# A change to a kernel

A Trainium2 kernel in raw Bass. Each change is traced through the code before it is run; then its result is given, and at the end why.

## The inputs

From the reference program:

~~~python
kernel_name = 'mk_dlrm_tower_d1_rec_r8_bd1ec0'
~~~

The reference program's inputs, by name, type and shape:

~~~text
dense_ctx: float32 [512, 16]
ids: int32 [512, 39]
tbl_0: float32 [125000, 16]
tbl_1: float32 [1000, 16]
tbl_2: float32 [125000, 16]
tbl_3: float32 [12500, 16]
tbl_4: float32 [12500, 16]
tbl_5: float32 [1250, 16]
tbl_6: float32 [1000, 16]
tbl_7: float32 [1000, 16]
tbl_8: float32 [12500, 16]
tbl_9: float32 [1250, 16]
tbl_10: float32 [125000, 16]
tbl_11: float32 [1250, 16]
tbl_12: float32 [125000, 16]
tbl_13: float32 [1250, 16]
tbl_14: float32 [1250, 16]
tbl_15: float32 [1000, 16]
tbl_16: float32 [125000, 16]
tbl_17: float32 [12500, 16]
tbl_18: float32 [12500, 16]
tbl_19: float32 [125000, 16]
tbl_20: float32 [1000, 16]
tbl_21: float32 [125000, 16]
tbl_22: float32 [1250, 16]
tbl_23: float32 [1250, 16]
tbl_24: float32 [1250, 16]
tbl_25: float32 [125000, 16]
tbl_26: float32 [125000, 16]
tbl_27: float32 [12500, 16]
tbl_28: float32 [1000, 16]
tbl_29: float32 [1000, 16]
tbl_30: float32 [1250, 16]
tbl_31: float32 [125000, 16]
tbl_32: float32 [1250, 16]
tbl_33: float32 [1000, 16]
tbl_34: float32 [1250, 16]
tbl_35: float32 [12500, 16]
tbl_36: float32 [1000, 16]
tbl_37: float32 [12500, 16]
tbl_38: float32 [12500, 16]
W_top1: float32 [272, 512]
b_top1: float32 [512]
W_top2: float32 [512, 256]
b_top2: float32 [256]
W_top3: float32 [256, 1]
L0_rec_w0: float32 [39, 39, 128]
L0_rec_w1: float32 [39, 64, 128]
L0_rec_w2: float32 [39, 64, 128]
L0_rec_b0: float32 [128]
L0_rec_b1: float32 [128]
L0_rec_b2: float32 [128]
~~~

## The kernel

This version passes the check below.

~~~python
from contextlib import ExitStack
import numpy as np
import concourse.bass as bass
from concourse import mybir
F32 = mybir.dt.float32
F32R = mybir.dt.float32r
I32 = mybir.dt.int32
ALU = mybir.AluOpType
ACT = mybir.ActivationFunctionType
AX_X = mybir.AxisListType.X
BATCH = 512
FIELDS = 39
DIM = 16
MAPS = 128
HALF = MAPS // 2
DENSE = 16
HID1, HID2 = 512, 256
P = 128
CHUNK_ROWS = 32
COLS = CHUNK_ROWS * DIM
CHUNKS = BATCH // CHUNK_ROWS
REP = 3
RF = REP * FIELDS
SLOTS = -(-CHUNK_ROWS // REP)
SLOT_ROWS = [min(REP, CHUNK_ROWS - REP * i) for i in range(SLOTS)]
STORED_ROWS = 64
SHIFTS = (FIELDS + 1) // 2
L0_TILES = -(-SHIFTS // REP)
L0_ROWS = [min(REP, SHIFTS - REP * j) * FIELDS for j in range(L0_TILES)]
L12_TILES = -(-FIELDS // 2)
L12_ROWS = [min(2, FIELDS - 2 * t) * HALF for t in range(L12_TILES)]
assert FIELDS + REP * (L0_TILES - 1) + REP - 1 <= STORED_ROWS and 2 * L12_TILES <= STORED_ROWS
GROUP = 2
L0_GROUPS = -(-L0_TILES // GROUP)
L12_GROUPS = L12_TILES // GROUP
GROUPS = L0_GROUPS + 2 * L12_GROUPS
PROLOGUE = L0_GROUPS + L12_GROUPS
PRODUCT_SLOTS = 8
assert GROUPS % PRODUCT_SLOTS == 0
L0_AT, L2_AT, L1_AT = 0, L0_GROUPS, L0_GROUPS + L12_GROUPS
PROLOGUE_AT = GROUPS - PROLOGUE
SPLIT = (1, 3, 5, 7)
SPLITS = 2 * len(SPLIT)
PART_SLOTS = 4
assert SPLITS % PART_SLOTS == 0
LOAD_TILES = 4
LOADS = L12_TILES // LOAD_TILES
def interaction_tower(nc, tables, ids, bases, x_select,
                      w0_upper, w0_lower, w1, w2, b0, b1, b2,
                      dense_t, w_top1, b_top1, w_top2, b_top2, w_top3, out):
    ctx = ExitStack()
    with ctx:
        def sb(name, shape, dt=F32):
            return ctx.enter_context(nc.sbuf_tensor(name, shape, dt))
        def bank(name):
            return ctx.enter_context(nc.psum_tensor(name, [P, COLS], F32))
        def sem(name):
            return ctx.enter_context(nc.semaphore(name))
        x_dram = nc.dram_tensor("x_dram", (CHUNKS, STORED_ROWS, COLS), F32, kind="Internal").ap()
        ids_sb = sb("ids_sb", [RF, CHUNKS * SLOTS], I32)
        bases_sb = sb("bases_sb", [RF, CHUNKS * SLOTS], I32)
        rows_sb = sb("rows_sb", [RF, CHUNKS * SLOTS], I32)
        x_sel = sb("x_sel", [RF, REP, RF])
        w0_sb = sb("w0_sb", [RF, L0_TILES, MAPS])
        w1_sb = sb("w1_sb", [P, L12_TILES, MAPS])
        w2_sb = sb("w2_sb", [P, L12_TILES, MAPS])
        w1_hi = sb("w1_hi", [P, len(SPLIT) * GROUP, MAPS], F32R)
        w1_lo = sb("w1_lo", [P, len(SPLIT) * GROUP, MAPS], F32R)
        w2_hi = sb("w2_hi", [P, len(SPLIT) * GROUP, MAPS], F32R)
        w2_lo = sb("w2_lo", [P, len(SPLIT) * GROUP, MAPS], F32R)
        bias_sb = sb("bias_sb", [P, 3])
        wt1_sb = sb("wt1_sb", [P, 2, HID1])
        wt1d_sb = sb("wt1d_sb", [DENSE, HID1])
        bt1_sb = sb("bt1_sb", [P, HID1 // P])
        wt2_sb = sb("wt2_sb", [P, HID1 // P, HID2])
        bt2_sb = sb("bt2_sb", [P, HID2 // P])
        wt3_sb = sb("wt3_sb", [P, HID2 // P])
        dense_sb = sb("dense_sb", [DENSE, BATCH])
        rows_now = sb("rows_now", [RF, SLOTS], I32)
        gathered = sb("gathered", [RF, SLOTS * DIM])
        x_rep = sb("x_rep", [RF, COLS])
        x_shifted = sb("x_shifted", [RF, L0_TILES, COLS])
        x_spread = sb("x_spread", [P, L12_TILES, COLS])
        products = sb("products", [P, PRODUCT_SLOTS, GROUP, COLS])
        parts_hi = sb("parts_hi", [P, PART_SLOTS, GROUP, COLS], F32R)
        parts_lo = sb("parts_lo", [P, PART_SLOTS, GROUP, COLS], F32R)
        x1 = sb("x1", [P, COLS])
        x2 = sb("x2", [P, COLS])
        direct0 = sb("direct0", [P, COLS])
        direct1 = sb("direct1", [P, COLS])
        direct2 = sb("direct2", [P, COLS])
        feats = sb("feats", [P, 2, BATCH])
        y_sb = sb("y_sb", [1, BATCH])
        w0l_sb = x_spread[0:RF, 0:2, :].rearrange("p a n -> p (a n)")[:, 0:L0_TILES * MAPS].rearrange(
            "p (j s) -> p j s", s=MAPS)
        hid1 = products[:, 0:2, :, :].rearrange("p a b n -> p (a b) n")
        hid2 = products[:, 2, :, :]
        x_bank = bank("x_bank")
        z0, z1, z2 = bank("z0"), bank("z1"), bank("z2")
        tower_banks = [bank(f"tower{n}") for n in range(4)]
        hid1_banks = tower_banks
        hid2_banks = [z0, z1]
        y_bank = z2
        ids_in = sem("ids_in")
        consts_in = sem("consts_in")
        w0_in = sem("w0_in")
        w12_in = sem("w12_in")
        tower_in = sem("tower_in")
        pool_waits = sem("pool_waits")
        rows_known = sem("rows_known")
        w0_ready = sem("w0_ready")
        w_hi_ready = sem("w_hi_ready")
        w_lo_ready = sem("w_lo_ready")
        rows_copied = sem("rows_copied")
        gathers_done = sem("gathers_done")
        x_selected = sem("x_selected")
        x_copied = sem("x_copied")
        x_stored = sem("x_stored")
        x_shifted_in = sem("x_shifted_in")
        x_spread_in = [sem(f"x_spread_in{q}") for q in range(LOADS)]
        products_made = sem("products_made")
        his_made = sem("his_made")
        los_made = sem("los_made")
        groups_used = sem("groups_used")
        z0_read = sem("z0_read")
        z1_read = sem("z1_read")
        z2_read = sem("z2_read")
        direct0_summed = sem("direct0_summed")
        direct1_summed = sem("direct1_summed")
        direct2_summed = sem("direct2_summed")
        tower_mm = sem("tower_mm")
        tower_act = sem("tower_act")
        stored = sem("stored")
        block = ctx.enter_context(nc.Block())
        def group(c, place):
            return GROUPS * (c + 1) - PROLOGUE_AT + place
        def split(c, rank):
            return SPLITS * (c + 1) - SPLITS // 2 + rank
        SPLIT_PLACES = [L2_AT + g for g in SPLIT] + [L1_AT + g for g in SPLIT]
        def since(count, semaphore, eng):
            if not isinstance(count, int) or count > 0:
                eng.wait_ge(semaphore, count)
        @block.sync
        def _(sp):
            sp.dma_start(ids_sb[:, :], ids).then_inc(ids_in, 16)
            sp.dma_start(bases_sb[:, :], bases).then_inc(ids_in, 16)
            sp.dma_start(x_sel[:, :, :], x_select).then_inc(consts_in, 16)
            sp.dma_start(w0_sb[:, :, :], w0_upper).then_inc(w0_in, 16)
            sp.dma_start(w0l_sb, w0_lower).then_inc(w0_in, 16)
            sp.dma_start(bias_sb[:, 0:1], b0).then_inc(consts_in, 16)
            sp.dma_start(bias_sb[:, 1:2], b1).then_inc(consts_in, 16)
            sp.dma_start(bias_sb[:, 2:3], b2).then_inc(consts_in, 16)
            whole = (L12_TILES - 1) * P
            for w_sb, w in ((w1_sb, w1), (w2_sb, w2)):
                sp.dma_start(w_sb[:, 0:L12_TILES - 1, :],
                             w[0:whole, :].rearrange("(t p) s -> p t s", p=P)).then_inc(w12_in, 16)
                sp.dma_start(w_sb[0:HALF, L12_TILES - 1, :], w[whole:whole + HALF, :]).then_inc(w12_in, 16)
            def store_x(c):
                sp.wait_ge(x_copied, c + 1)
                sp.dma_start(x_dram[c], x_rep[0:STORED_ROWS, :]).then_inc(x_stored, 16)
                sp.wait_ge(x_stored, 16 * (c + 1))
            def load_shifted(c):
                for r in range(REP):
                    tiles = len(range(r, SHIFTS, REP))
                    src = x_dram[c, r:r + FIELDS, :]
                    sp.dma_start(
                        x_shifted[r * FIELDS:(r + 1) * FIELDS, 0:tiles, :],
                        bass.AP(tensor=src.tensor, offset=src.offset,
                                ap=[[COLS, FIELDS], [REP * COLS, tiles], [1, COLS]])).then_inc(x_shifted_in, 16)
            def load_spread(c, q):
                t0 = q * LOAD_TILES
                for i in range(2):
                    src = x_dram[c, 2 * t0 + i:2 * (t0 + LOAD_TILES - 1) + i + 1:2, :]
                    sp.dma_start(x_spread[i * HALF:(i + 1) * HALF, t0:t0 + LOAD_TILES, :],
                                 src.partition_broadcast(HALF)).then_inc(x_spread_in[q], 16)
            store_x(0)
            load_shifted(0)
            sp.wait_ge(w0_ready, 1)
            for q in range(LOADS):
                load_spread(0, q)
            sp.dma_start(wt1_sb[:, :, :], w_top1[0:2 * P, :].rearrange("(a p) m -> p a m", p=P)).then_inc(tower_in, 16)
            sp.dma_start(wt1d_sb[:, :], w_top1[2 * P:2 * P + DENSE, :]).then_inc(tower_in, 16)
            sp.dma_start(wt2_sb[:, :, :], w_top2.rearrange("(a p) m -> p a m", p=P)).then_inc(tower_in, 16)
            sp.dma_start(bt1_sb[:, :], b_top1).then_inc(tower_in, 16)
            sp.dma_start(bt2_sb[:, :], b_top2).then_inc(tower_in, 16)
            sp.dma_start(wt3_sb[:, :], w_top3).then_inc(tower_in, 16)
            sp.dma_start(dense_sb[:, :], dense_t).then_inc(tower_in, 16)
            store_x(1)
            sp.wait_ge(products_made, L0_GROUPS)
            load_shifted(1)
            def turn(c, more):
                if more:
                    store_x(c + 2)
                    sp.wait_ge(products_made, group(c, L2_AT))
                    load_shifted(c + 2)
                for q in range(LOADS):
                    sp.wait_ge(products_made, group(c, L2_AT + (q + 1) * LOAD_TILES // GROUP))
                    load_spread(c + 1, q)
            with sp.Fori(0, CHUNKS - 2) as c:
                turn(c, True)
            turn(CHUNKS - 2, False)
            sp.wait_ge(tower_act, HID1 // P + HID2 // P + 1)
            sp.dma_start(out, y_sb[:, :]).then_inc(stored, 16)
            sp.wait_ge(stored, 16)
        @block.gpsimd
        def _(pool):
            def wait(semaphore, count):
                pool.wait_ge(semaphore, count)
                pool.sem_inc(pool_waits, 1)
            def gather(c):
                nc.gpsimd.tensor_copy(rows_now[:, :], rows_sb[:, bass.ds(c * SLOTS, SLOTS)]).then_inc(rows_copied, 1)
                wait(rows_copied, c + 1)
                for i in range(SLOTS):
                    n = SLOT_ROWS[i] * FIELDS
                    nc.gpsimd.indirect_dma_start(
                        out=gathered[0:n, i * DIM:(i + 1) * DIM], out_offset=None, in_=tables,
                        in_offset=bass.IndirectOffsetOnAxis(ap=rows_now[0:n, i:i + 1], axis=0),
                    ).then_inc(gathers_done, 16)
            wait(rows_known, 1)
            gather(0)
            with pool.Fori(1, CHUNKS) as c:
                wait(x_selected, c)
                gather(c)
        @block.scalar
        def _(act):
            def copy_x(c):
                act.wait_ge(x_selected, c + 1)
                if not isinstance(c, int) or c > 0:
                    act.wait_ge(products_made, group(c - 2, L2_AT) if not isinstance(c, int) or c > 1
                                else L0_GROUPS)
                    act.wait_ge(x_stored, 16 * c)
                nc.scalar.activation(x_rep[:, :], x_bank[0:RF, :], ACT.Copy).then_inc(x_copied, 1)
            def layer_out(z, z_made, z_read, x_next, x_used, direct, sums, bias_at):
                act.wait_ge(groups_used, z_made)
                since(x_used, products_made, act)
                bias = bias_sb[:, bias_at:bias_at + 1]
                nc.scalar.activation(x_next[0:HALF, :], z[0:HALF, :], ACT.Relu, bias=bias[0:HALF]).then_inc(z_read, 1)
                nc.scalar.activation(x_next[HALF:P, :], z[0:HALF, :], ACT.Relu, bias=bias[0:HALF]).then_inc(z_read, 1)
                act.wait_ge(*sums)
                nc.scalar.activation(direct[HALF:P, :], z[HALF:P, :], ACT.Relu, bias=bias[HALF:P]).then_inc(z_read, 1)
            def layer0_out(c):
                layer_out(z0, group(c, L2_AT) if not isinstance(c, int) or c >= 0 else L0_GROUPS, z0_read,
                          x1, group(c, 0) if not isinstance(c, int) or c >= 0 else 0,
                          direct0, (direct0_summed, c + 2), 0)
            def layer1_out(c):
                layer_out(z1, group(c, 0), z1_read, x2, group(c - 1, L1_AT), direct1, (direct1_summed, c + 1), 1)
            def layer2_out(c, at=L2_AT):
                act.wait_ge(groups_used, group(c, at + L12_GROUPS))
                act.wait_ge(direct2_summed, c + 1)
                nc.scalar.activation(direct2[:, :], z2[:, :], ACT.Relu, bias=bias_sb[:, 2:3]).then_inc(z2_read, 1)
            def high_part(c, rank, shift=0):
                place = SPLIT_PLACES[rank] - shift
                act.wait_ge(products_made, group(c, place) + 1)
                if rank >= PART_SLOTS:
                    if not isinstance(c, int) or c >= 0:
                        act.wait_ge(groups_used, group(c, SPLIT_PLACES[rank - PART_SLOTS]) + 1)
                else:
                    act.wait_ge(groups_used, group(c - 1, SPLIT_PLACES[rank + SPLITS - PART_SLOTS]) + 1)
                nc.scalar.activation(parts_hi[:, rank % PART_SLOTS, :, :], products[:, place % PRODUCT_SLOTS, :, :],
                                     ACT.Copy).then_inc(his_made, 1)
            act.sem_inc(z2_read, 1)
            act.wait_ge(consts_in, 4 * 16)
            copy_x(0)
            act.wait_ge(w12_in, 4 * 16)
            for w_sb, w_hi in ((w1_sb, w1_hi), (w2_sb, w2_hi)):
                for n, g in enumerate(SPLIT):
                    nc.scalar.activation(w_hi[:, GROUP * n:GROUP * (n + 1), :], w_sb[:, GROUP * g:GROUP * (g + 1), :],
                                         ACT.Copy).then_inc(w_hi_ready, 1)
            copy_x(1)
            layer0_out(-1)
            for rank in range(SPLITS // 2, SPLITS):
                high_part(-1, rank)
            def turn(c, more):
                layer1_out(c)
                if more:
                    copy_x(c + 2)
                for rank in range(SPLITS // 2):
                    high_part(c, rank)
                    if rank == 1:
                        layer0_out(c)
                for rank in range(SPLITS // 2, SPLITS):
                    high_part(c, rank)
                layer2_out(c)
            with act.Fori(0, CHUNKS - 2) as c:
                turn(c, True)
            turn(CHUNKS - 2, False)
            layer1_out(CHUNKS - 1)
            for rank in range(SPLITS // 2):
                high_part(CHUNKS - 1, rank, L2_AT)
            layer2_out(CHUNKS - 1, 0)
            act.wait_ge(tower_in, 7 * 16)
            for m in range(HID1 // P):
                act.wait_ge(tower_mm, m + 1)
                nc.scalar.activation(hid1[:, m, :], hid1_banks[m][:, :], ACT.Relu,
                                     bias=bt1_sb[:, m:m + 1]).then_inc(tower_act, 1)
            for m in range(HID2 // P):
                act.wait_ge(tower_mm, HID1 // P + m + 1)
                nc.scalar.activation(hid2[:, m, :], hid2_banks[m][:, :], ACT.Relu,
                                     bias=bt2_sb[:, m:m + 1]).then_inc(tower_act, 1)
            act.wait_ge(tower_mm, HID1 // P + HID2 // P + 1)
            nc.scalar.activation(y_sb[:, :], y_bank[0:1, :], ACT.Copy).then_inc(tower_act, 1)
        @block.vector
        def _(dve):
            dve.sem_inc(direct0_summed, 1)
            dve.sem_inc(direct1_summed, 1)
            dve.sem_inc(direct2_summed, 1)
            dve.wait_ge(ids_in, 2 * 16)
            nc.vector.tensor_tensor(rows_sb[:, :], ids_sb[:, :], bases_sb[:, :], ALU.add).then_inc(rows_known, 1)
            dve.wait_ge(w0_in, 2 * 16)
            nc.vector.tensor_tensor(w0_sb[:, :, :], w0_sb[:, :, :], w0l_sb, ALU.add).then_inc(w0_ready, 1)
            for k, (w_sb, w_hi, w_lo) in enumerate(((w1_sb, w1_hi, w1_lo), (w2_sb, w2_hi, w2_lo))):
                for n, g in enumerate(SPLIT):
                    dve.wait_ge(w_hi_ready, k * len(SPLIT) + n + 1)
                    part = slice(GROUP * n, GROUP * (n + 1))
                    nc.vector.tensor_tensor(w_lo[:, part, :], w_sb[:, GROUP * g:GROUP * (g + 1), :],
                                            w_hi[:, part, :].bitcast(F32), ALU.subtract).then_inc(w_lo_ready, 1)
            def multiply(c, place, tiles, spread, x):
                since(group(c, place) - PRODUCT_SLOTS + 1, groups_used, dve)
                n = spread.shape[0]
                nc.vector.tensor_tensor(products[0:n, place % PRODUCT_SLOTS, 0:tiles, :], spread,
                                        x[0:n, :].unsqueeze(1).to_broadcast([n, tiles, COLS]),
                                        ALU.mult).then_inc(products_made, 1)
            def layer0_products(c, at=L0_AT):
                dve.wait_ge(x_copied, c + 2)
                dve.wait_ge(x_shifted_in, 16 * REP * (c + 2))
                for g in range(L0_GROUPS):
                    t0, t1 = g * GROUP, min((g + 1) * GROUP, L0_TILES)
                    multiply(c, at + g, t1 - t0, x_shifted[0:min(L0_ROWS[t0:t1]), t0:t1, :], x_rep)
            def low_part(c, rank, shift=0):
                place = SPLIT_PLACES[rank] - shift
                dve.wait_ge(his_made, split(c, rank) + 1)
                nc.vector.tensor_tensor(parts_lo[:, rank % PART_SLOTS, :, :], products[:, place % PRODUCT_SLOTS, :, :],
                                        parts_hi[:, rank % PART_SLOTS, :, :].bitcast(F32),
                                        ALU.subtract).then_inc(los_made, 1)
            def layer_products(c, at, x, first_rank, loaded, shift, sums):
                for g in range(L12_GROUPS):
                    if loaded is not None and g % (LOAD_TILES // GROUP) == 0:
                        dve.wait_ge(x_spread_in[g * GROUP // LOAD_TILES], 2 * 16 * loaded)
                    multiply(c, at + g, GROUP, x_spread[:, g * GROUP:(g + 1) * GROUP, :], x)
                    if g - 1 in SPLIT:
                        low_part(c, first_rank + SPLIT.index(g - 1), shift)
                    if g in sums:
                        sums[g]()
            def layer1_products(c, sums):
                dve.wait_ge(z0_read, 3 * (c + 1) + 2)
                layer_products(c, L1_AT, x1, SPLITS // 2, c + 2, 0, sums)
            def layer2_products(c, sums, at=L2_AT):
                dve.wait_ge(z1_read, 3 * c + 2)
                layer_products(c, at, x2, 0, None, L2_AT - at, sums)
            def sum_direct(direct, to, half, c, summed):
                lo, n = (0, P) if half == 1 else (HALF, HALF)
                nc.vector.tensor_reduce(
                    feats[to:to + n, half, bass.ds(c * CHUNK_ROWS, CHUNK_ROWS)],
                    direct[lo:P, :].rearrange("p (b d) -> p b d", d=DIM), AX_X, ALU.add).then_inc(summed, 1)
            def sum0(c):
                dve.wait_ge(z0_read, 3 * c + 3)
                sum_direct(direct0, 0, 0, c, direct0_summed)
            def sum1(c):
                dve.wait_ge(z1_read, 3 * c + 3)
                sum_direct(direct1, HALF, 0, c, direct1_summed)
            def sum2(c):
                dve.wait_ge(z2_read, c + 2)
                sum_direct(direct2, 0, 1, c, direct2_summed)
            layer0_products(-1, PROLOGUE_AT)
            layer1_products(-1, {4: lambda: sum0(0)})
            with dve.Fori(0, CHUNKS - 1) as c:
                layer0_products(c)
                layer2_products(c, {2: lambda: sum1(c), L12_GROUPS - 1: lambda: sum0(c + 1)})
                layer1_products(c, {L12_GROUPS - 1: lambda: sum2(c)})
            layer2_products(CHUNKS - 1, {2: lambda: sum1(CHUNKS - 1)}, 0)
            sum2(CHUNKS - 1)
        @block.tensor
        def _(pe):
            def select_x(c):
                pe.wait_ge(gathers_done, 16 * SLOTS * (c + 1))
                since(c, x_copied, pe)
                cols = x_bank[0:RF, :].rearrange("p (b d) -> p b d", d=DIM)
                for r in range(REP):
                    k = sum(r < rows for rows in SLOT_ROWS)
                    n = SLOT_ROWS[k - 1] * FIELDS
                    last = nc.tensor.matmul(
                        cols[:, r:r + REP * (k - 1) + 1:REP, :], x_sel[0:n, r, :],
                        gathered[0:n, 0:k * DIM].rearrange("p (i d) -> p i d", d=DIM), start=True, stop=True)
                last.then_inc(x_selected, 1)
            def layer0(c, at=L0_AT, between=None):
                for g in range(L0_GROUPS):
                    pe.wait_ge(products_made, group(c, at + g) + 1)
                    for t in range(g * GROUP, min((g + 1) * GROUP, L0_TILES)):
                        n = L0_ROWS[t]
                        last = nc.tensor.matmul(z0[:, :], w0_sb[0:n, t, :],
                                                products[0:n, (at + g) % PRODUCT_SLOTS, t % GROUP, :],
                                                start=(t == 0), stop=(t == L0_TILES - 1))
                    last.then_inc(groups_used, 1)
                    if g == 1 and between is not None:
                        between()
            def layer(c, at, z, w, w_hi, w_lo, first_rank):
                for g in range(L12_GROUPS):
                    place = (at + g) % PRODUCT_SLOTS
                    if g in SPLIT:
                        n = SPLIT.index(g)
                        rank = first_rank + n
                        pe.wait_ge(los_made, split(c, rank) + 1)
                        for i in range(GROUP):
                            hi = parts_hi[:, rank % PART_SLOTS, i, :]
                            lo = parts_lo[:, rank % PART_SLOTS, i, :]
                            for a, b in ((w_hi, hi), (w_lo, hi), (w_hi, lo)):
                                last = nc.tensor.matmul(z[:, :], a[:, GROUP * n + i, :], b, start=False, stop=False)
                    else:
                        pe.wait_ge(products_made, group(c, at + g) + 1)
                        for t in range(g * GROUP, (g + 1) * GROUP):
                            n = L12_ROWS[t]
                            last = nc.tensor.matmul(z[:, :], w[0:n, t, :], products[0:n, place, t % GROUP, :],
                                                    start=(t == 0), stop=(t == L12_TILES - 1))
                    last.then_inc(groups_used, 1)
            def layer1(c):
                layer(c, L1_AT, z1, w1_sb, w1_hi, w1_lo, SPLITS // 2)
            def layer2(c, at=L2_AT):
                layer(c, at, z2, w2_sb, w2_hi, w2_lo, 0)
            pe.wait_ge(consts_in, 4 * 16)
            select_x(0)
            pe.wait_ge(w0_ready, 1)
            select_x(1)
            layer0(-1, PROLOGUE_AT)
            pe.wait_ge(w12_in, 4 * 16)
            pe.wait_ge(w_lo_ready, 2 * len(SPLIT))
            layer1(-1)
            def turn(c, more):
                pe.wait_ge(z0_read, 3 * (c + 1))
                layer0(c, L0_AT, (lambda: select_x(c + 2)) if more else None)
                pe.wait_ge(z2_read, c + 1)
                layer2(c)
                pe.wait_ge(z1_read, 3 * (c + 1))
                layer1(c)
            with pe.Fori(0, CHUNKS - 2) as c:
                turn(c, True)
            turn(CHUNKS - 2, False)
            pe.wait_ge(z2_read, CHUNKS)
            layer2(CHUNKS - 1, 0)
            pe.wait_ge(tower_in, 7 * 16)
            pe.wait_ge(direct0_summed, CHUNKS + 1)
            pe.wait_ge(direct1_summed, CHUNKS + 1)
            pe.wait_ge(z0_read, 3 * CHUNKS)
            pe.wait_ge(z1_read, 3 * CHUNKS)
            for m in range(HID1 // P):
                cols = slice(m * P, (m + 1) * P)
                nc.tensor.matmul(hid1_banks[m][:, :], wt1d_sb[:, cols], dense_sb[:, :], start=True, stop=False)
                nc.tensor.matmul(hid1_banks[m][:, :], wt1_sb[:, 0, cols], feats[:, 0, :], start=False, stop=False)
            pe.wait_ge(z2_read, CHUNKS + 1)
            pe.wait_ge(direct2_summed, CHUNKS + 1)
            for m in range(HID1 // P):
                cols = slice(m * P, (m + 1) * P)
                nc.tensor.matmul(hid1_banks[m][:, :], wt1_sb[:, 1, cols], feats[:, 1, :],
                                 start=False, stop=True).then_inc(tower_mm, 1)
            for a in range(HID1 // P):
                pe.wait_ge(tower_act, a + 1)
                for m in range(HID2 // P):
                    mm = nc.tensor.matmul(hid2_banks[m][:, :], wt2_sb[:, a, m * P:(m + 1) * P],
                                          hid1[:, a, :], start=(a == 0), stop=(a == HID1 // P - 1))
                    if a == HID1 // P - 1:
                        mm.then_inc(tower_mm, 1)
            for m in range(HID2 // P):
                pe.wait_ge(tower_act, HID1 // P + m + 1)
                mm = nc.tensor.matmul(y_bank[0:1, :], wt3_sb[:, m:m + 1], hid2[:, m, :],
                                      start=(m == 0), stop=(m == HID2 // P - 1))
            mm.then_inc(tower_mm, 1)
def kernel(**inputs):
    import concourse.bacc as bacc
    from concourse.bass_utils import run_bass_kernel_spmd
    def arr(name):
        return np.ascontiguousarray(inputs[name])
    tables = [arr(f"tbl_{f}") for f in range(FIELDS)]
    starts = np.cumsum([0] + [t.shape[0] for t in tables[:-1]]).astype(np.int32)
    ids = arr("ids").astype(np.int32)
    padded = np.zeros((CHUNKS, SLOTS * REP, FIELDS), np.int32)
    padded[:, :CHUNK_ROWS] = ids.reshape(CHUNKS, CHUNK_ROWS, FIELDS)
    ids_laid = np.ascontiguousarray(
        padded.reshape(CHUNKS, SLOTS, REP, FIELDS).transpose(2, 3, 0, 1).reshape(RF, CHUNKS * SLOTS))
    bases = np.ascontiguousarray(np.tile(starts, REP)[:, None] + np.zeros((RF, CHUNKS * SLOTS), np.int32))
    f = np.arange(FIELDS)
    x_select = np.zeros((RF, REP, RF), np.float32)
    for r in range(REP):
        for q in range(REP):
            x_select[r * FIELDS + f, r, q * FIELDS + f] = 1
    w0 = arr("L0_rec_w0")
    upper = np.zeros((L0_TILES * REP, FIELDS, MAPS), np.float32)
    lower = np.zeros_like(upper)
    for s in range(SHIFTS):
        upper[s] = w0[f, (f + s) % FIELDS]
        if s:
            lower[s] = w0[(f + s) % FIELDS, f]
    def tiled(w):
        return np.ascontiguousarray(w.reshape(L0_TILES, RF, MAPS).transpose(1, 0, 2))
    def column(name, parts):
        return np.ascontiguousarray(arr(name).reshape(parts, P).T)
    feeds = {
        "tables": np.concatenate(tables, axis=0),
        "ids": ids_laid,
        "bases": bases,
        "x_select": x_select,
        "w0_upper": tiled(upper),
        "w0_lower": tiled(lower),
        "w1": arr("L0_rec_w1").reshape(FIELDS * HALF, MAPS),
        "w2": arr("L0_rec_w2").reshape(FIELDS * HALF, MAPS),
        "b0": column("L0_rec_b0", 1),
        "b1": column("L0_rec_b1", 1),
        "b2": column("L0_rec_b2", 1),
        "dense_t": np.ascontiguousarray(arr("dense_ctx").T),
        "w_top1": arr("W_top1"),
        "b_top1": column("b_top1", HID1 // P),
        "w_top2": arr("W_top2"),
        "b_top2": column("b_top2", HID2 // P),
        "w_top3": column("W_top3", HID2 // P),
    }
    nc = bacc.Bacc("TRN2", target_bir_lowering=False, num_devices=1)
    args = [nc.dram_tensor(f"in_{k}", a.shape, mybir.dt.from_np(a.dtype), kind="ExternalInput").ap()
            for k, a in feeds.items()]
    args.append(nc.dram_tensor("out_y", (1, BATCH), F32, kind="ExternalOutput").ap())
    interaction_tower(nc, *args)
    r = run_bass_kernel_spmd(nc, [{f"in_{k}": a for k, a in feeds.items()}], core_ids=[0])
    return r.results[0]["out_y"].reshape(BATCH, 1)
~~~

## The check

Each version is built for the chip and then run in the instruction-level simulator with its race detector on. The run must end, and the outputs must be finite and agree with the reference within bounds. A version can fail by a data race, a semaphore race, a deadlock, NaN or inf, wrong values, a read of memory that it has not written, or a refusal by the build. The simulator fills memory that was never written with NaN and refuses most reads of bytes that still belong to an earlier tile.

## Change 1, to the kernel above

~~~diff
--- before.py
+++ after.py
@@ -39,8 +39,12 @@
 assert GROUPS % PRODUCT_SLOTS == 0
 L0_AT, L2_AT, L1_AT = 0, L0_GROUPS, L0_GROUPS + L12_GROUPS
 PROLOGUE_AT = GROUPS - PROLOGUE
-SPLIT = (1, 3, 5, 7)
+SPLIT = (1, 2, 4, 5, 7, 8)
+WHOLE = tuple(g for g in range(L12_GROUPS) if g not in SPLIT)
 SPLITS = 2 * len(SPLIT)
+VECTOR_LOWS = (2,)
+GATHERS_AFTER = {4: 2, 5: 2, 6: 1, 7: 2, 9: 2, 10: 1, 11: 1}
+assert sum(GATHERS_AFTER.values()) == SLOTS
 PART_SLOTS = 4
 assert SPLITS % PART_SLOTS == 0
 LOAD_TILES = 4
@@ -62,8 +66,8 @@
         rows_sb = sb("rows_sb", [RF, CHUNKS * SLOTS], I32)
         x_sel = sb("x_sel", [RF, REP, RF])
         w0_sb = sb("w0_sb", [RF, L0_TILES, MAPS])
-        w1_sb = sb("w1_sb", [P, L12_TILES, MAPS])
-        w2_sb = sb("w2_sb", [P, L12_TILES, MAPS])
+        w1_sb = sb("w1_sb", [P, len(WHOLE) * GROUP, MAPS])
+        w2_sb = sb("w2_sb", [P, len(WHOLE) * GROUP, MAPS])
         w1_hi = sb("w1_hi", [P, len(SPLIT) * GROUP, MAPS], F32R)
         w1_lo = sb("w1_lo", [P, len(SPLIT) * GROUP, MAPS], F32R)
         w2_hi = sb("w2_hi", [P, len(SPLIT) * GROUP, MAPS], F32R)
@@ -78,27 +82,28 @@
         dense_sb = sb("dense_sb", [DENSE, BATCH])
         rows_now = sb("rows_now", [RF, SLOTS], I32)
         gathered = sb("gathered", [RF, SLOTS * DIM])
-        x_rep = sb("x_rep", [RF, COLS])
+        x_rows = sb("x_rows", [STORED_ROWS, COLS])
         x_shifted = sb("x_shifted", [RF, L0_TILES, COLS])
         x_spread = sb("x_spread", [P, L12_TILES, COLS])
         products = sb("products", [P, PRODUCT_SLOTS, GROUP, COLS])
         parts_hi = sb("parts_hi", [P, PART_SLOTS, GROUP, COLS], F32R)
         parts_lo = sb("parts_lo", [P, PART_SLOTS, GROUP, COLS], F32R)
-        x1 = sb("x1", [P, COLS])
-        x2 = sb("x2", [P, COLS])
-        direct0 = sb("direct0", [P, COLS])
-        direct1 = sb("direct1", [P, COLS])
+        direct01 = sb("direct01", [P, COLS])
         direct2 = sb("direct2", [P, COLS])
         feats = sb("feats", [P, 2, BATCH])
         y_sb = sb("y_sb", [1, BATCH])
         w0l_sb = x_spread[0:RF, 0:2, :].rearrange("p a n -> p (a n)")[:, 0:L0_TILES * MAPS].rearrange(
             "p (j s) -> p j s", s=MAPS)
+        stage = len(SPLIT) * GROUP * MAPS // COLS
+        w_stage = [x_spread[:, 2 + k * stage:2 + (k + 1) * stage, :].rearrange(
+            "p a (b s) -> p (a b) s", s=MAPS) for k in range(2)]
         hid1 = products[:, 0:2, :, :].rearrange("p a b n -> p (a b) n")
         hid2 = products[:, 2, :, :]
         x_bank = bank("x_bank")
+        x1 = bank("x1")
+        x2 = bank("x2")
         z0, z1, z2 = bank("z0"), bank("z1"), bank("z2")
-        tower_banks = [bank(f"tower{n}") for n in range(4)]
-        hid1_banks = tower_banks
+        hid1_banks = [bank("hid1_bank0"), bank("hid1_bank1"), x1, x_bank]
         hid2_banks = [z0, z1]
         y_bank = z2
         ids_in = sem("ids_in")
@@ -120,13 +125,13 @@
         x_spread_in = [sem(f"x_spread_in{q}") for q in range(LOADS)]
         products_made = sem("products_made")
         his_made = sem("his_made")
-        los_made = sem("los_made")
+        pool_lows = sem("pool_lows")
+        vector_lows = sem("vector_lows")
         groups_used = sem("groups_used")
         z0_read = sem("z0_read")
         z1_read = sem("z1_read")
         z2_read = sem("z2_read")
-        direct0_summed = sem("direct0_summed")
-        direct1_summed = sem("direct1_summed")
+        direct01_summed = sem("direct01_summed")
         direct2_summed = sem("direct2_summed")
         tower_mm = sem("tower_mm")
         tower_act = sem("tower_act")
@@ -137,9 +142,26 @@
         def split(c, rank):
             return SPLITS * (c + 1) - SPLITS // 2 + rank
         SPLIT_PLACES = [L2_AT + g for g in SPLIT] + [L1_AT + g for g in SPLIT]
+        def by_vector(rank):
+            return rank % len(SPLIT) in VECTOR_LOWS
+        def lows(c, rank):
+            mine = [q for q in range(SPLITS) if by_vector(q) == by_vector(rank)]
+            done = len(mine) * (c + 1) - len(mine) // 2 + sum(q <= rank for q in mine)
+            return (vector_lows if by_vector(rank) else pool_lows), done
         def since(count, semaphore, eng):
             if not isinstance(count, int) or count > 0:
                 eng.wait_ge(semaphore, count)
+        def load_weights(eng, w, w_whole, w_split):
+            for kept, groups in ((w_whole, WHOLE), (w_split, SPLIT)):
+                for n, g in enumerate(groups):
+                    t, full = g * GROUP, GROUP if g < L12_GROUPS - 1 else GROUP - 1
+                    eng.dma_start(kept[:, n * GROUP:n * GROUP + full, :],
+                                  w[t * P:(t + full) * P, :].rearrange("(t p) s -> p t s", p=P)).then_inc(w12_in, 16)
+                    if full < GROUP:
+                        rows = L12_ROWS[-1]
+                        eng.dma_start(kept[0:rows, n * GROUP + full, :],
+                                      w[(t + full) * P:(t + full) * P + rows, :]).then_inc(w12_in, 16)
+        WEIGHT_LOADS = 2 * (L12_GROUPS + 1)
         @block.sync
         def _(sp):
             sp.dma_start(ids_sb[:, :], ids).then_inc(ids_in, 16)
@@ -150,14 +172,10 @@
             sp.dma_start(bias_sb[:, 0:1], b0).then_inc(consts_in, 16)
             sp.dma_start(bias_sb[:, 1:2], b1).then_inc(consts_in, 16)
             sp.dma_start(bias_sb[:, 2:3], b2).then_inc(consts_in, 16)
-            whole = (L12_TILES - 1) * P
-            for w_sb, w in ((w1_sb, w1), (w2_sb, w2)):
-                sp.dma_start(w_sb[:, 0:L12_TILES - 1, :],
-                             w[0:whole, :].rearrange("(t p) s -> p t s", p=P)).then_inc(w12_in, 16)
-                sp.dma_start(w_sb[0:HALF, L12_TILES - 1, :], w[whole:whole + HALF, :]).then_inc(w12_in, 16)
+            load_weights(sp, w1, w1_sb, w_stage[0])
             def store_x(c):
                 sp.wait_ge(x_copied, c + 1)
-                sp.dma_start(x_dram[c], x_rep[0:STORED_ROWS, :]).then_inc(x_stored, 16)
+                sp.dma_start(x_dram[c], x_rows[:, :]).then_inc(x_stored, 16)
                 sp.wait_ge(x_stored, 16 * (c + 1))
             def load_shifted(c):
                 for r in range(REP):
@@ -176,6 +194,7 @@
             store_x(0)
             load_shifted(0)
             sp.wait_ge(w0_ready, 1)
+            sp.wait_ge(w_lo_ready, 2)
             for q in range(LOADS):
                 load_spread(0, q)
             sp.dma_start(wt1_sb[:, :, :], w_top1[0:2 * P, :].rearrange("(a p) m -> p a m", p=P)).then_inc(tower_in, 16)
@@ -207,43 +226,66 @@
             def wait(semaphore, count):
                 pool.wait_ge(semaphore, count)
                 pool.sem_inc(pool_waits, 1)
-            def gather(c):
+            def take_rows(c):
                 nc.gpsimd.tensor_copy(rows_now[:, :], rows_sb[:, bass.ds(c * SLOTS, SLOTS)]).then_inc(rows_copied, 1)
                 wait(rows_copied, c + 1)
-                for i in range(SLOTS):
+            def gather(slots):
+                for i in slots:
                     n = SLOT_ROWS[i] * FIELDS
                     nc.gpsimd.indirect_dma_start(
                         out=gathered[0:n, i * DIM:(i + 1) * DIM], out_offset=None, in_=tables,
                         in_offset=bass.IndirectOffsetOnAxis(ap=rows_now[0:n, i:i + 1], axis=0),
                     ).then_inc(gathers_done, 16)
+            def low_part(c, rank, shift=0):
+                place = SPLIT_PLACES[rank] - shift
+                pool.wait_ge(his_made, split(c, rank) + 1)
+                nc.gpsimd.tensor_tensor(parts_lo[:, rank % PART_SLOTS, :, :], products[:, place % PRODUCT_SLOTS, :, :],
+                                        parts_hi[:, rank % PART_SLOTS, :, :].bitcast(F32),
+                                        ALU.subtract).then_inc(pool_lows, 1)
+            def turn(c, ranks, gathers, shift=0):
+                slot = 0
+                for rank in ranks:
+                    if not by_vector(rank):
+                        low_part(c, rank, shift)
+                    n = GATHERS_AFTER.get(rank, 0) if gathers else 0
+                    if n and slot == 0:
+                        wait(x_selected, c + 3)
+                        take_rows(c + 3)
+                    gather(range(slot, slot + n))
+                    slot += n
+                gather(range(slot, SLOTS) if gathers else ())
             wait(rows_known, 1)
-            gather(0)
-            with pool.Fori(1, CHUNKS) as c:
-                wait(x_selected, c)
-                gather(c)
+            take_rows(0)
+            gather(range(SLOTS))
+            wait(x_selected, 1)
+            take_rows(1)
+            gather(range(SLOTS))
+            turn(-1, range(SPLITS // 2, SPLITS), True)
+            with pool.Fori(0, CHUNKS - 3) as c:
+                turn(c, range(SPLITS), True)
+            for c in range(CHUNKS - 3, CHUNKS - 1):
+                turn(c, range(SPLITS), False)
+            turn(CHUNKS - 1, range(SPLITS // 2), False, L2_AT)
         @block.scalar
         def _(act):
             def copy_x(c):
                 act.wait_ge(x_selected, c + 1)
-                if not isinstance(c, int) or c > 0:
-                    act.wait_ge(products_made, group(c - 2, L2_AT) if not isinstance(c, int) or c > 1
-                                else L0_GROUPS)
-                    act.wait_ge(x_stored, 16 * c)
-                nc.scalar.activation(x_rep[:, :], x_bank[0:RF, :], ACT.Copy).then_inc(x_copied, 1)
-            def layer_out(z, z_made, z_read, x_next, x_used, direct, sums, bias_at):
+                since(16 * c, x_stored, act)
+                nc.scalar.activation(x_rows[:, :], x_bank[0:STORED_ROWS, :], ACT.Copy).then_inc(x_copied, 1)
+            def layer_out(z, z_made, z_read, x_next, x_used, direct, summed, bias_at):
                 act.wait_ge(groups_used, z_made)
                 since(x_used, products_made, act)
                 bias = bias_sb[:, bias_at:bias_at + 1]
                 nc.scalar.activation(x_next[0:HALF, :], z[0:HALF, :], ACT.Relu, bias=bias[0:HALF]).then_inc(z_read, 1)
                 nc.scalar.activation(x_next[HALF:P, :], z[0:HALF, :], ACT.Relu, bias=bias[0:HALF]).then_inc(z_read, 1)
-                act.wait_ge(*sums)
-                nc.scalar.activation(direct[HALF:P, :], z[HALF:P, :], ACT.Relu, bias=bias[HALF:P]).then_inc(z_read, 1)
+                since(summed, direct01_summed, act)
+                nc.scalar.activation(direct, z[HALF:P, :], ACT.Relu, bias=bias[HALF:P]).then_inc(z_read, 1)
             def layer0_out(c):
-                layer_out(z0, group(c, L2_AT) if not isinstance(c, int) or c >= 0 else L0_GROUPS, z0_read,
-                          x1, group(c, 0) if not isinstance(c, int) or c >= 0 else 0,
-                          direct0, (direct0_summed, c + 2), 0)
+                prologue = isinstance(c, int) and c < 0
+                layer_out(z0, L0_GROUPS if prologue else group(c, L2_AT), z0_read,
+                          x1, 0 if prologue else group(c, 0), direct01[0:HALF, :], c + 1, 0)
             def layer1_out(c):
-                layer_out(z1, group(c, 0), z1_read, x2, group(c - 1, L1_AT), direct1, (direct1_summed, c + 1), 1)
+                layer_out(z1, group(c, 0), z1_read, x2, group(c - 1, L1_AT), direct01[HALF:P, :], 0, 1)
             def layer2_out(c, at=L2_AT):
                 act.wait_ge(groups_used, group(c, at + L12_GROUPS))
                 act.wait_ge(direct2_summed, c + 1)
@@ -252,23 +294,23 @@
                 place = SPLIT_PLACES[rank] - shift
                 act.wait_ge(products_made, group(c, place) + 1)
                 if rank >= PART_SLOTS:
-                    if not isinstance(c, int) or c >= 0:
+                    if not isinstance(c, int) or c >= 0 or rank - PART_SLOTS >= SPLITS // 2:
                         act.wait_ge(groups_used, group(c, SPLIT_PLACES[rank - PART_SLOTS]) + 1)
                 else:
                     act.wait_ge(groups_used, group(c - 1, SPLIT_PLACES[rank + SPLITS - PART_SLOTS]) + 1)
                 nc.scalar.activation(parts_hi[:, rank % PART_SLOTS, :, :], products[:, place % PRODUCT_SLOTS, :, :],
                                      ACT.Copy).then_inc(his_made, 1)
+            load_weights(act, w2, w2_sb, w_stage[1])
             act.sem_inc(z2_read, 1)
             act.wait_ge(consts_in, 4 * 16)
+            act.wait_ge(w12_in, 16 * WEIGHT_LOADS)
+            nc.scalar.activation(w1_hi[:, :, :], w_stage[0], ACT.Copy).then_inc(w_hi_ready, 1)
+            nc.scalar.activation(w2_hi[:, :, :], w_stage[1], ACT.Copy).then_inc(w_hi_ready, 1)
             copy_x(0)
-            act.wait_ge(w12_in, 4 * 16)
-            for w_sb, w_hi in ((w1_sb, w1_hi), (w2_sb, w2_hi)):
-                for n, g in enumerate(SPLIT):
-                    nc.scalar.activation(w_hi[:, GROUP * n:GROUP * (n + 1), :], w_sb[:, GROUP * g:GROUP * (g + 1), :],
-                                         ACT.Copy).then_inc(w_hi_ready, 1)
-            copy_x(1)
             layer0_out(-1)
             for rank in range(SPLITS // 2, SPLITS):
+                if rank == SPLITS // 2 + 2:
+                    copy_x(1)
                 high_part(-1, rank)
             def turn(c, more):
                 layer1_out(c)
@@ -301,19 +343,15 @@
             nc.scalar.activation(y_sb[:, :], y_bank[0:1, :], ACT.Copy).then_inc(tower_act, 1)
         @block.vector
         def _(dve):
-            dve.sem_inc(direct0_summed, 1)
-            dve.sem_inc(direct1_summed, 1)
             dve.sem_inc(direct2_summed, 1)
             dve.wait_ge(ids_in, 2 * 16)
             nc.vector.tensor_tensor(rows_sb[:, :], ids_sb[:, :], bases_sb[:, :], ALU.add).then_inc(rows_known, 1)
             dve.wait_ge(w0_in, 2 * 16)
             nc.vector.tensor_tensor(w0_sb[:, :, :], w0_sb[:, :, :], w0l_sb, ALU.add).then_inc(w0_ready, 1)
-            for k, (w_sb, w_hi, w_lo) in enumerate(((w1_sb, w1_hi, w1_lo), (w2_sb, w2_hi, w2_lo))):
-                for n, g in enumerate(SPLIT):
-                    dve.wait_ge(w_hi_ready, k * len(SPLIT) + n + 1)
-                    part = slice(GROUP * n, GROUP * (n + 1))
-                    nc.vector.tensor_tensor(w_lo[:, part, :], w_sb[:, GROUP * g:GROUP * (g + 1), :],
-                                            w_hi[:, part, :].bitcast(F32), ALU.subtract).then_inc(w_lo_ready, 1)
+            for k, (w_hi, w_lo) in enumerate(((w1_hi, w1_lo), (w2_hi, w2_lo))):
+                dve.wait_ge(w_hi_ready, k + 1)
+                nc.vector.tensor_tensor(w_lo[:, :, :], w_stage[k], w_hi[:, :, :].bitcast(F32),
+                                        ALU.subtract).then_inc(w_lo_ready, 1)
             def multiply(c, place, tiles, spread, x):
                 since(group(c, place) - PRODUCT_SLOTS + 1, groups_used, dve)
                 n = spread.shape[0]
@@ -321,23 +359,23 @@
                                         x[0:n, :].unsqueeze(1).to_broadcast([n, tiles, COLS]),
                                         ALU.mult).then_inc(products_made, 1)
             def layer0_products(c, at=L0_AT):
-                dve.wait_ge(x_copied, c + 2)
+                dve.wait_ge(x_selected, c + 2)
                 dve.wait_ge(x_shifted_in, 16 * REP * (c + 2))
                 for g in range(L0_GROUPS):
                     t0, t1 = g * GROUP, min((g + 1) * GROUP, L0_TILES)
-                    multiply(c, at + g, t1 - t0, x_shifted[0:min(L0_ROWS[t0:t1]), t0:t1, :], x_rep)
+                    multiply(c, at + g, t1 - t0, x_shifted[0:min(L0_ROWS[t0:t1]), t0:t1, :], x_bank)
             def low_part(c, rank, shift=0):
                 place = SPLIT_PLACES[rank] - shift
                 dve.wait_ge(his_made, split(c, rank) + 1)
                 nc.vector.tensor_tensor(parts_lo[:, rank % PART_SLOTS, :, :], products[:, place % PRODUCT_SLOTS, :, :],
                                         parts_hi[:, rank % PART_SLOTS, :, :].bitcast(F32),
-                                        ALU.subtract).then_inc(los_made, 1)
+                                        ALU.subtract).then_inc(vector_lows, 1)
             def layer_products(c, at, x, first_rank, loaded, shift, sums):
                 for g in range(L12_GROUPS):
                     if loaded is not None and g % (LOAD_TILES // GROUP) == 0:
                         dve.wait_ge(x_spread_in[g * GROUP // LOAD_TILES], 2 * 16 * loaded)
                     multiply(c, at + g, GROUP, x_spread[:, g * GROUP:(g + 1) * GROUP, :], x)
-                    if g - 1 in SPLIT:
+                    if g - 1 in SPLIT and by_vector(SPLIT.index(g - 1)):
                         low_part(c, first_rank + SPLIT.index(g - 1), shift)
                     if g in sums:
                         sums[g]()
@@ -347,33 +385,32 @@
             def layer2_products(c, sums, at=L2_AT):
                 dve.wait_ge(z1_read, 3 * c + 2)
                 layer_products(c, at, x2, 0, None, L2_AT - at, sums)
-            def sum_direct(direct, to, half, c, summed):
-                lo, n = (0, P) if half == 1 else (HALF, HALF)
+            def sum_direct(direct, half, c, summed):
                 nc.vector.tensor_reduce(
-                    feats[to:to + n, half, bass.ds(c * CHUNK_ROWS, CHUNK_ROWS)],
-                    direct[lo:P, :].rearrange("p (b d) -> p b d", d=DIM), AX_X, ALU.add).then_inc(summed, 1)
-            def sum0(c):
+                    feats[:, half, bass.ds(c * CHUNK_ROWS, CHUNK_ROWS)],
+                    direct[:, :].rearrange("p (b d) -> p b d", d=DIM), AX_X, ALU.add).then_inc(summed, 1)
+            def sum01(c):
+                dve.wait_ge(z1_read, 3 * c + 3)
                 dve.wait_ge(z0_read, 3 * c + 3)
-                sum_direct(direct0, 0, 0, c, direct0_summed)
-            def sum1(c):
-                dve.wait_ge(z1_read, 3 * c + 3)
-                sum_direct(direct1, HALF, 0, c, direct1_summed)
+                sum_direct(direct01, 0, c, direct01_summed)
             def sum2(c):
                 dve.wait_ge(z2_read, c + 2)
-                sum_direct(direct2, 0, 1, c, direct2_summed)
+                sum_direct(direct2, 1, c, direct2_summed)
             layer0_products(-1, PROLOGUE_AT)
-            layer1_products(-1, {4: lambda: sum0(0)})
+            layer1_products(-1, {})
             with dve.Fori(0, CHUNKS - 1) as c:
                 layer0_products(c)
-                layer2_products(c, {2: lambda: sum1(c), L12_GROUPS - 1: lambda: sum0(c + 1)})
+                layer2_products(c, {2: lambda: sum01(c)})
                 layer1_products(c, {L12_GROUPS - 1: lambda: sum2(c)})
-            layer2_products(CHUNKS - 1, {2: lambda: sum1(CHUNKS - 1)}, 0)
+            layer2_products(CHUNKS - 1, {2: lambda: sum01(CHUNKS - 1)}, 0)
             sum2(CHUNKS - 1)
         @block.tensor
         def _(pe):
-            def select_x(c):
+            def select_x(c, made=None):
                 pe.wait_ge(gathers_done, 16 * SLOTS * (c + 1))
                 since(c, x_copied, pe)
+                if made is not None:
+                    pe.wait_ge(products_made, made)
                 cols = x_bank[0:RF, :].rearrange("p (b d) -> p b d", d=DIM)
                 for r in range(REP):
                     k = sum(r < rows for rows in SLOT_ROWS)
@@ -382,7 +419,7 @@
                         cols[:, r:r + REP * (k - 1) + 1:REP, :], x_sel[0:n, r, :],
                         gathered[0:n, 0:k * DIM].rearrange("p (i d) -> p i d", d=DIM), start=True, stop=True)
                 last.then_inc(x_selected, 1)
-            def layer0(c, at=L0_AT, between=None):
+            def layer0(c, at=L0_AT):
                 for g in range(L0_GROUPS):
                     pe.wait_ge(products_made, group(c, at + g) + 1)
                     for t in range(g * GROUP, min((g + 1) * GROUP, L0_TILES)):
@@ -391,15 +428,13 @@
                                                 products[0:n, (at + g) % PRODUCT_SLOTS, t % GROUP, :],
                                                 start=(t == 0), stop=(t == L0_TILES - 1))
                     last.then_inc(groups_used, 1)
-                    if g == 1 and between is not None:
-                        between()
             def layer(c, at, z, w, w_hi, w_lo, first_rank):
                 for g in range(L12_GROUPS):
                     place = (at + g) % PRODUCT_SLOTS
                     if g in SPLIT:
                         n = SPLIT.index(g)
                         rank = first_rank + n
-                        pe.wait_ge(los_made, split(c, rank) + 1)
+                        pe.wait_ge(*lows(c, rank))
                         for i in range(GROUP):
                             hi = parts_hi[:, rank % PART_SLOTS, i, :]
                             lo = parts_lo[:, rank % PART_SLOTS, i, :]
@@ -409,7 +444,8 @@
                         pe.wait_ge(products_made, group(c, at + g) + 1)
                         for t in range(g * GROUP, (g + 1) * GROUP):
                             n = L12_ROWS[t]
-                            last = nc.tensor.matmul(z[:, :], w[0:n, t, :], products[0:n, place, t % GROUP, :],
+                            kept = WHOLE.index(g) * GROUP + t % GROUP
+                            last = nc.tensor.matmul(z[:, :], w[0:n, kept, :], products[0:n, place, t % GROUP, :],
                                                     start=(t == 0), stop=(t == L12_TILES - 1))
                     last.then_inc(groups_used, 1)
             def layer1(c):
@@ -419,14 +455,16 @@
             pe.wait_ge(consts_in, 4 * 16)
             select_x(0)
             pe.wait_ge(w0_ready, 1)
-            select_x(1)
             layer0(-1, PROLOGUE_AT)
-            pe.wait_ge(w12_in, 4 * 16)
-            pe.wait_ge(w_lo_ready, 2 * len(SPLIT))
+            select_x(1, L0_GROUPS)
+            pe.wait_ge(w12_in, 16 * WEIGHT_LOADS)
+            pe.wait_ge(w_lo_ready, 2)
             layer1(-1)
             def turn(c, more):
                 pe.wait_ge(z0_read, 3 * (c + 1))
-                layer0(c, L0_AT, (lambda: select_x(c + 2)) if more else None)
+                layer0(c)
+                if more:
+                    select_x(c + 2, group(c, L2_AT))
                 pe.wait_ge(z2_read, c + 1)
                 layer2(c)
                 pe.wait_ge(z1_read, 3 * (c + 1))
@@ -437,8 +475,7 @@
             pe.wait_ge(z2_read, CHUNKS)
             layer2(CHUNKS - 1, 0)
             pe.wait_ge(tower_in, 7 * 16)
-            pe.wait_ge(direct0_summed, CHUNKS + 1)
-            pe.wait_ge(direct1_summed, CHUNKS + 1)
+            pe.wait_ge(direct01_summed, CHUNKS)
             pe.wait_ge(z0_read, 3 * CHUNKS)
             pe.wait_ge(z1_read, 3 * CHUNKS)
             for m in range(HID1 // P):
~~~

### Trace

1. Hunks in order.
- Constants: `SPLIT` has six groups, so `SPLITS = 12`. New `WHOLE = (0,3,6,9)`, `VECTOR_LOWS`, `GATHERS_AFTER`.
- Buffers: `w1_sb`/`w2_sb` shrink to 8 tiles. `x_rep` becomes `x_rows` (64 partitions). `x1`, `x2` move to PSUM. `direct0`/`direct1` merge into `direct01`. `w_stage` aliases `x_spread`. `hid1_banks` reuses `x1` and `x_bank`.
- Semaphores: `los_made` splits into `pool_lows`/`vector_lows`; `direct01_summed` replaces two.
- Helpers: `lows`, `load_weights` (on the SP and ACT queues), `WEIGHT_LOADS`.
- SP: stores from `x_rows`, waits `w_lo_ready` 2.
- Pool: low parts interleaved with gathers.
- ACT: new `copy_x`, `layer_out`, weight split, part-slot wait, prologue order.
- DVE: products read `x_bank`; fewer lows; `sum01`.
- PE: `select_x` moved and given a products wait; `lows` waits; `WHOLE.index`; tower waits.

2. Constants. `CHUNK_ROWS = 32` and `REP = 3` give `SLOTS = 11`; 39 fields give `L0_GROUPS = 4`, `L12_GROUPS = 10`, `GROUPS = 24`, `group(c, place) = 24c + 14 + place`. The gather counts 2+2+1+2+2+1+1 sum to 11, and 12 % 4 = 0. Groups 0 and 9 are in `WHOLE`, so `start=(t == 0)` and the stop still occur.

3. Space. PSUM holds x_bank, x1, x2, z0, z1, z2 and two hid1 banks: eight of eight. SBUF adds a third more split weights, but loses 24 KiB of whole weights and four 2 KiB tiles. The total is about 182 KiB against about 208 usable.

4. Weight loads. Each weight issues four WHOLE loads plus the half tile plus six SPLIT loads, 11 in all. The half tile is rows 2432 to 2495, and 39*64 = 2496, so it stays inside. `WEIGHT_LOADS = 22`, and both waits ask for 352, the whole total, so two issuing queues cannot meet them early. The stage is 6*2*128/512 = 3 tiles: slices 2:5 and 5:8, clear of `w0l_sb` in 0:2. Does `load_spread(0)` overwrite a stage still being read? `sp.wait_ge(w_lo_ready, 2)` comes first, and each low wait on `w_hi_ready` covers ACT's read.

5. `x_bank` now has three users. Can ACT's `copy_x` and DVE's multiply read it together, which the Trainium skill's PSUM page calls a collision even for two reads? DVE waits `x_shifted_in` 48(c+2). Those loads follow `store_x(c+1)`, which waits `x_copied` c+2. The copy of that chunk has therefore ended. The next overwrite is `select_x(c+2, group(c, L2_AT))`: it waits `x_copied` c+2 and products through layer 0 of c. Prologue: `select_x(1, L0_GROUPS)` waits 4 products. All three users are ordered.

6. `x1` and `x2` in PSUM. ACT writes 4-byte F32, and DVE takes one PSUM input and one SBUF input, which is allowed. `layer0_out(c)` rewrites x1 after `products_made >= group(c,0)`, the end of layer 1 of c-1. `layer1_out(c)` rewrites x2 after `group(c-1, L1_AT)`, the end of layer 2 of c-1. DVE reads after both z-read increments (`3*(c+1)+2`, `3*c+2`). No bank is shared in time.

7. `x_rows`: `since(16*c, x_stored, act)` protects the old store; `x_rows` no longer feeds DVE, so the removed products wait has no reader left.

8. `direct01`. `layer1_out` passes 0, so no wait guards `direct01[HALF:P]`. Can `layer1_out(c)` overwrite it before `sum01(c-1)` reads it? ACT ran `layer0_out(c-1)` earlier in its stream, and that waits `direct01_summed >= c`, which is `sum01(c-1)`. For c = 15, `layer0_out(14)` waits 15. For c = 0 there is no reader. `sum01(c)` waits both z reads at 3c+3: `layer1_out(c)` and `layer0_out(c-1)`. Halves match the former feats layout. Does ACT's wait for `sum01(c)` deadlock? DVE reaches it after group 2 of layer 2, needing only `layer1_out(c)` from this ACT turn, which is issued first. The vector low of group 4 comes later, at g = 5.

9. Low counts. Vector ranks are 2 and 8; Pool has ten. `lows(-1, 8)` = 0-1+2 = 1; `lows(-1, 6)` = 0-5+6 = 1; `lows(0, 2)` = 2-1+1 = 2; `lows(15, 2)` = 32, matching 1+30+1. Each semaphore has a single incrementing engine. `split(-1, 6)+1 = 1` is the first hi.

10. Part slots. In the prologue ranks 6..9 use slots 2,3,0,1 for the first time. Ranks 10 and 11 pass `rank - PART_SLOTS >= SPLITS // 2` and wait for 6 and 7. In c = 0, ranks 0..3 wait for ranks 8..11 of -1. PE's use of a group waits on its low, so reuse also covers the Pool or DVE reader, and products slots are protected the same way.

11. Final chunk. Ranks 4 and 5 wait on unshifted `SPLIT_PLACES[0]` and `[1]`: group(15,5)+1 = 380 and 381, whereas the shifted places need 376 and 377. Is 380 reachable before rank 4? The base is 374, so 380 means groups 0..5 used, and 381 groups 0..6. Rank 4 is group 7 and rank 5 is group 8. Groups 0..6 need only ranks 0..3, and DVE may make products up to eight slots ahead. The waits are too strong but reachable, and `rank 4` needs products index 382, which needs only groups_used 374. No cycle.

12. Pool. `low_part` touches SBUF only, so the ban on PSUM is met. Prologue: low 6, then `wait(x_selected, 2)`, satisfied by `select_x(1)` after layer 0 with chunk 1 already gathered. Prologue gathers issue 7 slots after ranks 6..11, and the trailing `gather(range(slot, SLOTS))` issues the other 4. Loop c = 0..12 gathers chunks 3..15. `wait(x_selected, c+3)` after rank 4 needs `select_x(c+2)`, which PE issues before layer 2 of c, and whose gathers were issued in turn c-1. `gathered` and `rows_now` are rewritten only after that select, which waited all earlier gathers; `rows_copied` orders the Pool copy before the DMA.

13. Deadlock through `copy_x(c+2)` ahead of the high parts: it needs PE's layer 0 of c. Those products need slots freed by layer 1 of c-1, whose highs and lows precede turn c. `store_x(c+2)` follows, then loads for layer 1. In the prologue `copy_x(1)` sits before rank 8. Layer 1 products before it need chunk 0 loads, and these precede `store_x(1)` on SP. No cycle closes.

14. Tower. `x1` was last read by layer 1 products of 14, and PE's whole group 9 waited for them. `x_bank` was last read by layer 0 products of 14. Both are finished before the tower matmuls; `direct01_summed` reaches 16 = `CHUNKS`, and `start=True` resets both banks.

15. Unwritten bytes: `w1_sb` tile for group 9 keeps rows 64..127 unwritten, but the matmul takes `n = 64`. Split groups have full 128-row tiles.

16. Weighing: no fault was found. The riskiest access is the unguarded write of `direct01[HALF:P]`, closed by `since(summed, direct01_summed, act)` in the preceding `layer0_out`. A smaller doubt is F32R output from Pool's `tensor_tensor`, on which the Trainium skill does not say. The forecast is a pass.

Verdict before the run: it passes the check (chance of passing: 83 in 100).

### Result

The version passed the check.

## Why change 1 passed

A near version failed with a data race:

~~~text
RaceCondition: Single-core race (core 0)
WRITE(parts_hi) without proper synchronization with prior op READ(parts_hi) which is Pool instruction #30, but this WRITE is only synchronized with Pool instructions through #17.
Prior Instruction I-330 :  PL TensorTensor wait:S[his_made]>=1 out=[dt.float32r@parts_lo_set+2048:[[4096, 128], [1, 1024]]] in=[dt.float32@products_set+7168:[[8192, 128], [1, 1024]], dt.float32@parts_hi_set+2048:[[4096, 128], [1, 1024]]] op=AluOpType.subtract  update:S[pool_lows]++1
[cut]
~~~

From that version to this one (the hunks that bear on the fault; 4 others are left out):

~~~diff
--- before.py
+++ after.py
@@ -292,5 +295,5 @@
                 act.wait_ge(products_made, group(c, place) + 1)
                 if rank >= PART_SLOTS:
-                    if not isinstance(c, int) or c >= 0:
+                    if not isinstance(c, int) or c >= 0 or rank - PART_SLOTS >= SPLITS // 2:
                         act.wait_ge(groups_used, group(c, SPLIT_PLACES[rank - PART_SLOTS]) + 1)
                 else:
~~~

The near version broke at the prologue's reuse of `parts_hi`. With six split groups, `high_part(-1, rank)` runs for ranks 6 to 11 on four slots: ranks 6 to 9 take slots 2, 3, 0, 1, and ranks 10 and 11 take slots 2 and 3 again. In the kernel before the change, the prologue had only ranks 4 to 7, one per slot, so skipping the wait for `c < 0` was safe.

The added test `or rank - PART_SLOTS >= SPLITS // 2` makes ranks 10 and 11 wait on `groups_used` for ranks 6 and 7. PE counts a group only after `pe.wait_ge(*lows(c, rank))`, so that wait also covers the Pool subtract.

The near version lacks that test. Its message names a Pool subtract with `his_made>=1`, reading `parts_hi_set+2048` and `products_set+7168`. A slot is 1024 elements, so these are slot 2 and product slot 7: rank 6, place 15. The printed message does not give the write's address, but it must overlap slot 2. The next write there is rank 10, and the one after it, rank 2 of chunk 0, does wait for rank 10's group, so the unordered write is rank 10. The deciding rule is the message's: a write must be synchronized with the prior read.

The trace in hindsight. The forecast was right. Step 10 decided it: "Ranks 10 and 11 pass `rank - PART_SLOTS >= SPLITS // 2` and wait for 6 and 7."

Step 3 is false in its parts. "a third more split weights": each of the four tensors grows from 8 to 12 tiles, half more, 8 KiB in all. "24 KiB of whole weights": two tensors drop from 20 to 8 tiles, 12 KiB in all. "four 2 KiB tiles": three go, since `x1` and `x2` leave SBUF and `direct01` replaces two. Its total of about 182 KiB holds.

Step 16 ranked `direct01` as riskiest; the near run shows `parts_hi`. The pass settles the doubt over Pool's F32R output for the build and simulator only; the chip is not run.

To carry over. When a change raises the number of items a prologue sends through a fixed ring of slots, recount whether the prologue now wraps, and check that any wait skipped for the first trip is taken for the wrapped items.
